# Deeper buffering of the expert-tile pipeline after the woven phase: four PSUM banks for turned rows, three for expert outputs, and a one-tile longer lead on ScalarE, VectorE and TensorE

A Trainium2 kernel in raw Bass, reviewed for correctness before it was run.

## The reference

~~~python
import numpy as np
import jax
import jax.numpy as jnp
def _softmax(x, axis=-1):
    return jax.nn.softmax(x, axis=axis)
def _gelu(x):
    return jax.nn.gelu(x, approximate=True)
def _silu(x):
    return jax.nn.silu(x)
def _sigmoid(x):
    return jax.nn.sigmoid(x)
def _layernorm(x, axis=-1, eps=1e-05):
    m = jnp.mean(x, axis=axis, keepdims=True)
    v = jnp.var(x, axis=axis, keepdims=True)
    return (x - m) / jnp.sqrt(v + eps)
def _scatter_add(tgt, idx, src, axis=0):
    return tgt.at[idx].add(src)
def _segment_sum(src, seg, n):
    return jax.ops.segment_sum(src, seg, n)
kernel_name = 'mk_adj_ffn_d1_adj_r2_02df37'
def setup_inputs(seed: int=0):
    np.random.seed(seed)
    _w = jnp.asarray
    def _rec_inputs():
        import jax
        import jax.numpy as jnp
        _gk = jax.random.key(seed)
        x = -0.0002928 + 1 * jax.random.normal(jax.random.fold_in(_gk, 1), (128, 128, 256), jnp.float32)
        _a = jax.random.bernoulli(jax.random.fold_in(_gk, 2), 0.03125, (128, 128, 128))
        _a = jnp.logical_or(_a, jnp.swapaxes(_a, -1, -2))
        _a = jnp.logical_or(_a, jnp.eye(128, dtype=bool))
        _af = _a.astype(jnp.float32)
        _af = _af * jax.random.uniform(jax.random.fold_in(_gk, 3), (128, 128, 128), jnp.float32, 0.05, 1)
        adj = _af
        return (x, adj)
    x, adj = _rec_inputs()
    def _L0_gnn_setup():
        import jax, jax.numpy as jnp
        import numpy as np
        B, N, DIN, DOUT, K = (4, 1024, 256, 256, 3)
        key = jax.random.key(seed)
        ks = jax.random.split(key, 8)
        X = jax.random.normal(ks[0], (B, N, DIN), dtype=jnp.float32)
        A = jax.random.uniform(ks[1], (B, N, N), dtype=jnp.float32)
        Wv = jax.random.normal(ks[2], (DIN, DOUT), dtype=jnp.float32) * 0.02
        bv = jax.random.normal(ks[3], (DOUT,), dtype=jnp.float32) * 0.02
        aw = jax.random.normal(ks[4], (2 * DOUT, 1), dtype=jnp.float32) * 0.05
        ab = jax.random.normal(ks[5], (1,), dtype=jnp.float32) * 0.05
        Wk = jax.random.normal(ks[6], (K, DIN, DOUT), dtype=jnp.float32) * 0.02
        bk = jax.random.normal(ks[7], (K, DOUT), dtype=jnp.float32) * 0.02
        return {'X': X, 'A': A, 'Wv': Wv, 'bv': bv, 'aw': aw, 'ab': ab, 'Wk': Wk, 'bk': bk}
    _L0_gnn_all = _L0_gnn_setup()
    _L0_gnn_in = {k: v for k, v in _L0_gnn_all.items() if k in ('Wv', 'bv', 'aw', 'ab', 'Wk', 'bk')}
    del _L0_gnn_all
    def _L0_ffn_setup():
        import jax, jax.numpy as jnp
        import numpy as np
        CAPACITY_FACTOR = 1.2
        key = jax.random.key(seed)
        k1, k2, k3 = jax.random.split(key, 3)
        B, S, D, E = (8, 2048, 256, 16)
        x = jax.random.normal(k1, (B, S, D), dtype=jnp.float32)
        switch_w = jax.random.normal(k2, (E, D), dtype=jnp.float32) * 0.02
        switch_b = jnp.zeros((E,), dtype=jnp.float32)
        expert_w = jax.random.normal(k3, (E, D, D), dtype=jnp.float32) * 0.02
        expert_b = jnp.zeros((E, D), dtype=jnp.float32)
        return {'x': x, 'switch_w': switch_w, 'switch_b': switch_b, 'expert_w': expert_w, 'expert_b': expert_b}
    _L0_ffn_all = _L0_ffn_setup()
    _L0_ffn_in = {k: v for k, v in _L0_ffn_all.items() if k in ('switch_w', 'switch_b', 'expert_w', 'expert_b')}
    del _L0_ffn_all
    return {'x': x, 'adj': adj, 'L0_gnn_Wv': _L0_gnn_in['Wv'], 'L0_gnn_bv': _L0_gnn_in['bv'], 'L0_gnn_aw': _L0_gnn_in['aw'], 'L0_gnn_ab': _L0_gnn_in['ab'], 'L0_gnn_Wk': _L0_gnn_in['Wk'], 'L0_gnn_bk': _L0_gnn_in['bk'], 'L0_ffn_switch_w': _L0_ffn_in['switch_w'], 'L0_ffn_switch_b': _L0_ffn_in['switch_b'], 'L0_ffn_expert_w': _L0_ffn_in['expert_w'], 'L0_ffn_expert_b': _L0_ffn_in['expert_b']}
def reference(x, adj, L0_gnn_Wv, L0_gnn_bv, L0_gnn_aw, L0_gnn_ab, L0_gnn_Wk, L0_gnn_bk, L0_ffn_switch_w, L0_ffn_switch_b, L0_ffn_expert_w, L0_ffn_expert_b):
    import jax
    import jax.numpy as jnp
    def _L0_gnn_ref(X, A, Wv, bv, aw, ab, Wk, bk):
        import jax, jax.numpy as jnp
        import numpy as np
        B, N, DIN, DOUT, K = (4, 1024, 256, 256, 3)
        d = Wv.shape[1]
        Xw = X @ Wv + bv
        sj = Xw @ aw[:d, 0]
        si = Xw @ aw[d:, 0]
        e = jax.nn.leaky_relu(sj[:, None, :] + si[:, :, None] + ab[0], negative_slope=0.2)
        alpha_matrix = A * jnp.exp(e)
        transition = alpha_matrix / (jnp.sum(alpha_matrix, axis=-1, keepdims=True) + 1e-12)
        H = jnp.zeros(X.shape[:-1] + (d,), dtype=X.dtype)
        Xk = X
        for k in range(Wk.shape[0]):
            H = H + Xk @ Wk[k] + bk[k]
            Xk = jnp.einsum('bij,bjd->bid', transition, Xk)
        return jax.nn.relu(H)
    def _L0_ffn_ref(x, switch_w, switch_b, expert_w, expert_b):
        import jax, jax.numpy as jnp
        import numpy as np
        CAPACITY_FACTOR = 1.2
        B, S, D = x.shape
        E = switch_w.shape[0]
        N = B * S
        xf = x.reshape(N, D)
        logits = xf @ switch_w.T + switch_b
        probs = jax.nn.softmax(logits, axis=-1)
        route_probs = jnp.max(probs, axis=-1)
        routes = jnp.argmax(probs, axis=-1)
        oh = jax.nn.one_hot(routes, E, dtype=jnp.int32)
        pos = jnp.take_along_axis(jnp.cumsum(oh, axis=0), routes[:, None], axis=1)[:, 0] - 1
        capacity = int(CAPACITY_FACTOR * N / E)
        keep = pos < capacity
        buf = jnp.zeros((E, capacity, D), dtype=xf.dtype).at[routes, pos].set(xf)
        y = jnp.einsum('ecd,efd->ecf', buf, expert_w) + expert_b[:, None, :]
        gathered = y[routes, jnp.minimum(pos, capacity - 1)]
        out = jnp.where(keep[:, None], gathered, xf) * route_probs[:, None]
        return out.reshape(B, S, D)
    x = x + _L0_gnn_ref(_layernorm(x, axis=-1), adj, L0_gnn_Wv, L0_gnn_bv, L0_gnn_aw, L0_gnn_ab, L0_gnn_Wk, L0_gnn_bk)
    x = x + _L0_ffn_ref(_layernorm(x, axis=-1), L0_ffn_switch_w, L0_ffn_switch_b, L0_ffn_expert_w, L0_ffn_expert_b)
    return x
_drawn_inputs = setup_inputs
def setup_inputs(seed=0):
    import zlib
    import numpy as np
    out = dict(_drawn_inputs(seed))
    spreads = {'L0_ffn_switch_b': (0.0, 0.1), 'L0_ffn_expert_b': (0.0, 0.772)}
    factors = {'L0_gnn_Wv': 3.259, 'L0_gnn_bv': 8.0, 'L0_gnn_aw': 3.327}
    for name, (base, spread) in spreads.items():
        noise = np.random.default_rng([zlib.crc32(name.encode()), seed]).standard_normal(out[name].shape)
        drawn = base * np.exp(spread * noise) if base else spread * noise
        out[name] = jnp.asarray(drawn.astype(out[name].dtype))
    for name, factor in factors.items():
        out[name] = (out[name] * factor).astype(out[name].dtype)
    return out
~~~

## The kernel before

This version passed the check below.

Parts that the change does not touch are left out, as marked.

~~~python
from contextlib import ExitStack
import concourse.bass as bass
from concourse import mybir
P = 128
ALU = mybir.AluOpType
ACT = mybir.ActivationFunctionType
F32 = mybir.dt.float32
F32R = mybir.dt.float32r
BF16 = mybir.dt.bfloat16
U32 = mybir.dt.uint32
I32 = mybir.dt.int32
AX_X = mybir.AxisListType.X
EPS = 1e-5
ROW_EPS = 1e-12
SLOPE = 0.2
CAPACITY_FACTOR = 1.2
BODY = 16
G = 4
FILL_AT = 1
NOWHERE = 1.0e6
LAG_X1 = 2
LAG_XFT = 3
LAG_ROUTE = 7
LAG_OUT = 10
LEAD_STATS = 7
LEAD_X0 = 2
LEAD_XT = 1
FIRST_STEP = 4
LAG_TILE = 16
def graph_then_experts(nc, x, adj, WvT, bv, aw, ab, Wk, bk, swT, sb_, ewT, eb, out):
    B, N, D = x.shape
    KT = D // P
    E = swT.shape[1]
    TOK = B * N
    CAP = int(CAPACITY_FACTOR * TOK / E)
    TILES = P * E
    TOP = E * CAP + E - 1
    ROWS = E * (P + CAP)
    TILE_U = E * P
    ROW = D + 4
    NMR, RSTD, PROB, TOKEN = D, D + 1, D + 2, D + 3
    NV = 4
    W0C = D + NV
    PASSES = B // BODY
    RB, RI, RY = 4, 8, 8
    EPP = 2
    NB = BODY // G
    NG = B // G
    WOVEN = B + 1 - FIRST_STEP * G - LAG_TILE
    STEPPED = (NG - FIRST_STEP) * G
    LASTS = 2 * E - 1
    NT = STEPPED + LASTS
    assert N == P and Wk.shape[0] == 3 and B % BODY == 0 and G == 4
    rowbuf = nc.dram_tensor("rowbuf", [ROWS, ROW], F32, kind="Internal").ap()
    parts = nc.dram_tensor("parts", [2, E, D], F32R, kind="Internal").ap()
    with ExitStack() as ctx:
        def sb(name, shape, dt=F32):
            return ctx.enter_context(nc.sbuf_tensor(name, shape, dt))
        def psum(name):
            return ctx.enter_context(nc.psum_tensor(name, [P, 512], F32))
        def sem(name):
            return ctx.enter_context(nc.semaphore(name))
        ps_z0 = [psum("ps_z0a"), psum("ps_z0b")]
        ps_z12 = [psum("ps_z12a"), psum("ps_z12b")]
        ps_xt = psum("ps_xt")
        ps_t = psum("ps_t")
        ps_lg = [psum("ps_lga"), psum("ps_lgb")]
        ps_set = ps_lg[1]
        ps_log, ps_tile = ps_lg
        ps_bx = [*ps_z12, ps_tile]
        ps_by = ps_z0
        ident = sb("ident", [P, P])
        onesf = sb("onesf", [P, P])
        steps_bf = sb("steps_bf", [P, P], BF16)
        before_bf = sb("before_bf", [P, P], BF16)
        two_ones = sb("two_ones", [P, P], F32R)
        rev = sb("rev", [P, G, E])
        swb = sb("swb", [P, E])
        sw = sb("sw", [P, KT, E])
        lent = sb("lent", [P, RY, D])
        wvt = lent[:, 4:4 + KT, :]
        awt = sb("awt", [P, 2, KT])
        bvt = sb("bvt", [P, KT])
        bvb = lent[:, 6, :].rearrange("p (t m) -> p t m", t=KT)
        abt = sb("abt", [P, 1])
        first = sb("first", [P, G])
        cvec = sb("cvec", [P, NV])
        csum = sb("csum", [P, 2])
        cjs = sb("cjs", [P, 2])
# ... lines 90 to 118 left out
        x0 = sb("x0", [P, RB, D])
        xth = sb("xth", [P, RB, D], F32R)
        xtl = sb("xtl", [P, RB, D], F32R)
        svs = sb("svs", [P, 2, NV])
        e1 = sb("e1", [P, 2, N])
# ... lines 124 to 240 left out
        s_xft = sem("s_xft")
        s_xfe = sem("s_xfe")
        s_log = sem("s_log")
        s_lgr = sem("s_lgr")
        s_ro = sem("s_ro")
        s_df = sem("s_df")
# ... lines 247 to 260 left out
        b_xt = sem("b_xt")
        b_hi = sem("b_hi")
        b_lo = sem("b_lo")
        b_y = sem("b_y")
        b_fin = sem("b_fin")
        b_sc = [sem(f"b_sc{r}") for r in range(RY)]
        RO1, RO2 = 4, 8
# ... lines 268 to 276 left out
        def valid(it, rel):
            return not isinstance(it, int) or 0 <= it * BODY + rel < B
        def ge(eng, s, value):
            if not isinstance(value, int) or value > 0:
                eng.wait_ge(s, value)
        def alone(eng):
            eng.sem_inc(s_passed, 1)
        def bat(it, rel):
            return it * NB + rel // G
        def xr(i):
            return 2 + i % 2 if i < WOVEN else i % RB
        def before_in(i):
            return max((j for j in range(max(0, i - RB), i) if xr(j) == xr(i)), default=-1)
        def step_of(i):
            return min(i // G, STEPPED // G) + 1
        def woven(it, k):
            i = it * BODY + k - FIRST_STEP * G - LAG_TILE
            return i if 0 <= i < WOVEN else None
        IT, G30, G31 = PASSES - 1, BODY - 2 * G, BODY - G
        OUT_LEFT = B - LAG_OUT + 1
        fill = rin[:, RI - 1, :]
        ewh_f = ewh[:].rearrange("p e t f -> p (e t f)")
        ewl_f = ewl[:].rearrange("p e t f -> p (e t f)")
        ewr_f = ewr[:].rearrange("p e t f -> p (e t f)")
        EW = KT * D
        def piece_at(it, k):
            m = it * BODY + k - 1
            return m if 0 <= m < E * KT else None
        def piece(w, m):
            return w[:, m * D:(m + 1) * D]
        def staged(m):
            return ewr_f[:, m % (EPP * KT) * D:(m % (EPP * KT) + 1) * D]
        @block.sync
        def _(sp):
            xd = x.rearrange("(c g) n d -> c n g d", g=G)
            ad = adj.rearrange("(c g) n m -> c n g m", g=G)
            outd = out.rearrange("(c g) n d -> c n g d", g=G)
# ... lines 314 to 349 left out
            def load_tiles(i, m):
# ... lines 351 to 353 left out
                for i, first in zip(range(i, i + m), firsts):
                    if i >= RI:
                        sp.wait_ge(b_fin, i - RI + 1)
                    sp.dma_start(rin[:, i % RI, :], rowbuf[bass.ds(first, P, E), :]).then_inc(d_row[i % RI], 16)
            def load_step(c):
# ... lines 359 to 361 left out
                if c >= FIRST_STEP:
                    sp.wait_ge(s_tab, c - FIRST_STEP + 1)
                    load_tiles((c - FIRST_STEP) * G, G)
            for c in range(NG + 1):
                if c >= 3:
                    load_step(c - 3)
                if c == 0:
                    load_expert(2)
                if 2 * c + 3 < E:
                    load_expert(2 * c + 3)
                if c + NB < NG:
                    sp.wait_ge(s_x1, (c + 1) * G)
                    load(c + NB, c % NB)
# ... lines 375 to 382 left out
            store(NG - 1)
            sp.wait_ge(s_tab, NG - FIRST_STEP + 1)
            for i in range(STEPPED, NT, G):
                load_tiles(i, min(G, NT - i))
            for par in range(2):
                sp.wait_ge(d_out[par], 16 * (B // G // 2))
            for r in range(RY):
                sp.wait_ge(b_sc[r], 16 * len(range(r, NT, RY)))
        @block.gpsimd
        def _(pool):
# ... lines 393 to 476 left out
            def scatter(i):
                c = min(i // G + FIRST_STEP, NG - 1)
                if i % G == 0 and i <= STEPPED - G:
# ... lines 480 to 482 left out
                    pool.wait_ge(d_out[c % 2], 16 * (c // 2 + 1))
                pool.wait_ge(b_fin, i + 1)
                pool.indirect_dma_start(
                    out=out.rearrange("g n d -> (g n) d"),
# ... lines 487 to 512 left out
            tokens(IT, G30)
            pool.wait_ge(s_slot, NG - 1)
            row_scatter(IT, G30)
            row_scatter(IT, G30 + 1)
# ... lines 517 to 521 left out
            scatter(WOVEN)
            pool.wait_ge(s_slot, NG)
            for g in range(G31, BODY):
                row_scatter(IT, g)
# ... lines 526 to 528 left out
        def _(act):
# ... lines 530 to 535 left out
            def slot_fn(it, k):
# ... lines 537 to 542 left out
                if valid(it, g):
                    act.wait_ge(s_x0t, it * BODY + g + 1)
                    act.copy(xth[:, g % 2, :], ps_xt[:, 0:D]).then_inc(s_x0h, 1)
                if valid(it, gx):
                    turned_rows(it, gx)
                g = k - 1
                if valid(it, g):
                    act.wait_ge(s_tt, it * BODY + g + 1)
                    act.copy(tt[:, g % 2, :], ps_t[:, P:2 * P]).then_inc(s_tte, 1)
                go = k - LAG_OUT
                if valid(it, go):
                    default_rows(it, go)
                if valid(it, g):
                    act.wait_ge(s_tz2, it * BODY + g + 1)
                    act.copy(z1[:, g % 2, :], ps_z12[g % 2][:, D:2 * D]).then_inc(s_z1, 1)
                i = woven(it, k)
                if i is not None:
                    high(i)
                g = k
                if valid(it, g):
# ... lines 563 to 567 left out
                    act.wait_ge(s_z12, it * BODY + g + 1)
                    act.copy(z2[:, g % 2, :], ps_z12[g % 2][:, 0:D]).then_inc(s_z2, 1)
                g = k - LAG_X1 - G + 1
                if g % G == 0 and valid(it, g):
                    row_moments(it, g)
                g = k + LEAD_STATS - G
                if g % G == 0 and valid(it, g):
                    q = g // G % 2
                    act.wait_ge(s_mv1, it * BODY + g + G)
                    act.mul(nm1[:, q, :], mv1[:, q * G:(q + 1) * G, 0], -1.0)
                    act.add(ve1[:, q, :], mv1[:, q * G:(q + 1) * G, 1], EPS).then_inc(s_ve1, 1)
                g = k - LAG_ROUTE
                if g % G == 0 and valid(it, g):
                    exponentials(it, g)
                m = piece_at(it, k + 1)
                if m is not None:
                    act.wait_ge(d_ew[m // KT % EPP], 16 * (m // KT // EPP + 1))
                    act.copy(piece(ewh_f, m), staged(m)).then_inc(s_ewh, 1)
                i = woven(it, k + 1)
                if i is not None:
                    norm(i)
            def turned_rows(it, g):
                act.wait_ge(s_xft, it * BODY + g + 1)
                act.copy(xft[:], ps_xt[:, D:2 * D]).then_inc(s_xfe, 1)
            def default_rows(it, g):
                b2 = g // G % 2
# ... lines 594 to 598 left out
                               bias=oc[:, b2, j:j + 1], scale=oa[:, b2, j:j + 1]).then_inc(s_odw, 1)
            def row_moments(it, g):
                q = g // G % 2
                act.wait_ge(s_mv2, it * BODY + g + G)
                act.mul(nm2[:, q, :], mv2[:, q * G:(q + 1) * G, 0], -1.0)
                act.add(ve2[:, q, :], mv2[:, q * G:(q + 1) * G, 1], EPS).then_inc(s_ve2, 1)
            def exponentials(it, g):
                act.wait_ge(s_df, bat(it, g) + 1)
                act.activation(ex[:], df[:], ACT.Exp).then_inc(s_ex, 1)
            def norm(i):
                act.wait_ge(d_row[i % RI], 16 * (i // RI + 1))
                ge(act, b_xt, before_in(i) + 1)
                if i == WOVEN:
                    act.wait_ge(s_x0t, B)
                act.activation(x0[:, xr(i), :], rin[:, i % RI, 0:D], ACT.Identity, bias=rin[:, i % RI, NMR:NMR + 1],
                               scale=rin[:, i % RI, RSTD:RSTD + 1]).then_inc(b_xf, 1)
            def high(i):
                act.wait_ge(b_xt, i + 1)
                src = ps_tile if i < WOVEN else ps_bx[i % 3]
                act.copy(xth[:, xr(i), :], src[:, 0:D]).then_inc(b_hi, 1)
            def tile(i):
                if i + 1 < NT:
                    high(i + 1)
                if i + 3 < NT:
                    norm(i + 3)
            def first_moments(lo, signal):
                act.wait_ge(s_mv1, lo + 2)
                act.mul(nm1[:, 0, lo:lo + 2], mv1[:, lo:lo + 2, 0], -1.0)
                act.add(ve1[:, 0, lo:lo + 2], mv1[:, lo:lo + 2, 1], EPS).then_inc(signal, 1)
            first_moments(0, s_ve0)
            act.wait_ge(d_w12, 32)
            for kt in range(KT):
                act.copy(w12h[:, kt, :], w12r[:, kt, :]).then_inc(s_wh, 1)
            slot_fn(0, -LEAD_XT)
            first_moments(2, s_ve1)
            phase_a(act, slot_fn, 0, 1)
            turned_rows(IT, BODY - 2)
            norm(WOVEN)
            norm(WOVEN + 1)
            turned_rows(IT, BODY - 1)
            row_moments(IT, G31)
            high(WOVEN)
            default_rows(IT, OUT_LEFT - IT * BODY)
            norm(WOVEN + 2)
            high(WOVEN + 1)
            exponentials(IT, G31)
            high(WOVEN + 2)
            default_rows(IT, G30)
            norm(WOVEN + 3)
            default_rows(IT, G30 + 1)
            norm(WOVEN + 4)
            for i in range(WOVEN + 2, NT):
                tile(i)
                g = G30 + 2 + i - WOVEN - 2
                if g < BODY:
                    default_rows(IT, g)
        @block.vector
        def _(dve):
            vc = [0]
            def link(ins):
                vc[0] += 1
                ins.then_inc(s_vc, 1)
                dve.wait_ge(s_vc, vc[0])
            def remainders():
                for kt in range(KT):
                    dve.wait_ge(s_wh, kt + 1)
                    dve.tensor_tensor(w12l[:, kt, :], w12r[:, kt, :], w12h[:, kt, :].bitcast(F32),
                                      ALU.subtract).then_inc(s_w12l, 1)
            def attention_columns():
                dve.wait_ge(d_w0, 16)
# ... lines 669 to 674 left out
            def attention_constants():
                dve.tensor_tensor(w0l[:], w0r, w0h[:].bitcast(F32), ALU.subtract).then_inc(s_w0l, 1)
                dve.wait_ge(s_pe1, 1)
                link(dve.tensor_copy(cjs[:], ps_z0[1][:, 0:2]))
                link(dve.tensor_tensor(csum[:, 0:1], cjs[:, 0:1], cjs[:, 1:2], ALU.add))
                link(dve.tensor_tensor(cvec[:, 1:2], csum[:, 0:1], abt[:], ALU.add))
# ... lines 681 to 686 left out
            def expert_biases(it, k):
                if isinstance(it, int) and it == 0 and k == 0:
                    dve.wait_ge(d_eb, 16)
                    dve.tensor_copy(ebh[:], ebr[:]).then_inc(s_eb, 1)
                if isinstance(it, int) and it == 0 and k == 1:
                    dve.wait_ge(s_eb, 1)
                    dve.tensor_tensor(ebl[:], ebr[:], ebh[:].bitcast(F32), ALU.subtract).then_inc(s_eb, 1)
            def slot_fn(it, k):
                def n(rel):
                    return it * BODY + rel + 1
                def step(lag):
                    c, rest = divmod(it * BODY + k - lag, G)
                    return c if rest == 0 and FIRST_STEP <= c < NG - 1 else None
                counts, chooses = step(LAG_ROUTE + 3), step(LAG_ROUTE + 4)
                names, advances = step(LAG_ROUTE + 5), step(LAG_ROUTE + 6)
                gr = k - LAG_ROUTE
                gp = gr - 1
                routes = gr % G == 0 and valid(it, gr)
                places = gp % G == 0 and valid(it, gp)
                gf = gp - 1
                completes = gf % G == 0 and valid(it, gf)
                g = k - LAG_X1
                if valid(it, g):
# ... lines 710 to 723 left out
                if valid(it, g):
                    dve.wait_ge(s_x0h, n(g))
                    if valid(it, k - LAG_XFT):
                        dve.wait_ge(s_xfe, n(k - LAG_XFT))
                    dve.tensor_tensor(xtl[:, g % 2, :], ps_xt[:, 0:D], xth[:, g % 2, :].bitcast(F32),
                                      ALU.subtract).then_inc(s_x0l, 1)
# ... lines 730 to 753 left out
                if valid(it, g):
                    dve.wait_ge(s_z0, n(g))
                    dve.tensor_tensor(svs[:, g % 2, :], ps_z0[g % 2][:, D:W0C], cvec[:], ALU.add).then_inc(s_sv, 1)
                if counts is not None:
                    running(counts)
# ... lines 759 to 841 left out
            def biased_sum(it, g):
# ... lines 843 to 845 left out
                ge(dve, s_x1, it * BODY + g - 1)
                dve.tensor_tensor(hb[:, g % 2, :], ps_z0[g % 2][:, 0:D], bias[:], ALU.add).then_inc(s_hb, 1)
            def residual(it, g):
                r = g % BODY
# ... lines 850 to 862 left out
            NRO = 11
# ... lines 864 to 872 left out
            def scaled_logits(it, g):
# ... lines 874 to 877 left out
                dve.tensor_tensor(lg[:], per_expert(ps_log[:, g // G % 2 * G * E:(g // G % 2 + 1) * G * E]),
                                  over_experts(rows[:, r:r + G, RSTD]), ALU.mult).then_inc(s_lgr, 1)
            def add_bias(it, g):
                b = bat(it, g)
                if b == 0:
                    dve.wait_ge(d_r, 32)
                dve.wait_ge(s_lgr, b + 1)
                dve.tensor_tensor(lg[:], lg[:], swb[:].rearrange("p (o e) -> p o e", o=1).to_broadcast([P, G, E]),
                                  ALU.add).then_inc(s_lgb, 1)
# ... lines 887 to 949 left out
            NPK = 13
# ... lines 951 to 988 left out
            def tile_rows(c):
                after(c, 8)
                i = (c - FIRST_STEP) * G
                with nc.allow_low_precision(reason="whole numbers, summed in float32 and below 2**24"):
                    dve.tensor_reduce(tab_row[:, i:i + G], pick[:, 0:G, :], AX_X, ALU.add).then_inc(s_pick, 1)
            def tile_bounds(c):
# ... lines 995 to 1010 left out
            def last_step(c):
# ... lines 1012 to 1024 left out
                advanced(c)
            def last_tiles(turn):
                def link(n, ins):
                    ins.then_inc(s_pick, 1)
                    after(NG, n)
                count = count_of(NG - 1)
                if turn == 0:
                    after(NG, 0)
                    link(1, dve.scalar_tensor_tensor(left[:], count, float(TOP), done[:], ALU.min, ALU.subtract))
                    link(2, dve.tensor_scalar(left[:], left[:], float(TILE_U - E), None, ALU.add))
                    link(3, dve.tensor_scalar(full[:, 1:1 + E], left[:], -TILE_U, None, ALU.bitwise_and))
                    link(4, dve.tensor_tensor_scan(upto[:], ones_e[:], full[:], 0.0, ALU.mult, ALU.add))
                if turn == 1:
                    link(5, dve.tensor_tensor(start[:, 0:E], done[:], upto[:, 0:E], ALU.subtract))
                    link(6, dve.tensor_tensor(rise[:], start[:, 0:E], start[:, 1:1 + E], ALU.subtract))
                    link(7, dve.tensor_tensor(past, by_expert(upto[:, 1:1 + E], LASTS), by_tile(nth[:], LASTS),
                                              ALU.is_gt))
                if turn == 2:
                    link(8, dve.tensor_tensor(pick, step_u[:], by_expert(rise[:], LASTS), ALU.add))
                    link(9, dve.tensor_tensor(pick, pick, past, ALU.mult))
                if turn == 3:
                    link(10, dve.tensor_reduce(base[:], pick, AX_X, ALU.add))
                    link(11, dve.tensor_tensor(kept[:, 0:E], count, most[:], ALU.min))
                    link(12, dve.tensor_tensor(fall[:], kept[:, 0:E], kept[:, 1:1 + E], ALU.subtract))
                if turn == 4:
                    link(13, dve.tensor_tensor(pick, past, by_expert(fall[:], LASTS), ALU.mult))
                    link(14, dve.tensor_reduce(stop[:], pick, AX_X, ALU.add))
                if turn == 5:
                    link(15, dve.scalar_tensor_tensor(tab_row[:, STEPPED:NT], base[:], float(TOP), stop[:], ALU.min, ALU.min))
                    link(16, dve.tensor_tensor(over[:], base[:], stop[:], ALU.subtract))
                    link(17, dve.tensor_scalar(mask[:], over[:], p16[:, 0:1], float(TOK), ALU.subtract, ALU.mult))
                    dve.tensor_scalar(tab_exp[:, STEPPED:NT], tab_row[:, STEPPED:NT], E - 1, None,
                                      ALU.bitwise_and).then_inc(s_tab, 1)
            def low(i):
                dve.wait_ge(b_hi, i + 1)
                src = ps_tile if i < WOVEN else ps_bx[i % 3]
                dve.tensor_tensor(xtl[:, xr(i), :], src[:, 0:D], xth[:, xr(i), :].bitcast(F32),
                                  ALU.subtract).then_inc(b_lo, 1)
            def finish(i):
                c, r = i % RY, i % RI
                src = ps_tile[:, D:2 * D] if i < WOVEN else ps_by[i % 2][:, 0:D]
                dve.wait_ge(b_y, i + 1)
                ge(dve, b_sc[c], 16 * (i // RY))
                if i < STEPPED:
                    dve.tensor_copy(tok[:, c:c + 1], rin[:, r, TOKEN:ROW])
                else:
                    dve.tensor_tensor(tok[:, c:c + 1], rin[:, r, TOKEN:ROW], mask[:, i - STEPPED:i - STEPPED + 1],
                                      ALU.max)
                dve.scalar_tensor_tensor(yo[:, c, :], src, rin[:, r, PROB:PROB + 1],
                                         rin[:, r, 0:D], ALU.mult, ALU.add).then_inc(b_fin, 1)
            def tile(i):
                if i + 1 < NT:
                    low(i + 1)
                finish(i)
            dve.wait_ge(s_pc, 11)
            for g in range(G):
                input_stats(0, g)
                input_moments(0, g)
            remainders()
            dve.wait_ge(d_v, 16 * 4)
            for t in range(KT):
                link(dve.tensor_scalar(bvb[:, t, :], onesf[:], bvt[:, t:t + 1], None, ALU.mult))
            attention_columns()
            slot_fn(0, -LEAD_XT)
            attention_constants()
            slot_fn(0, 0)
            hop_biases()
            phase_a(dve, slot_fn, 1, 1)
            c = NG - 2
            norm_field(IT, G30)
            dropped(IT, G30)
# ... lines 1096 to 1105 left out
            running(c)
            low(WOVEN)
            starts(c)
            passed(c)
# ... lines 1110 to 1121 left out
            reached(c)
            limits(c)
            one_hot(IT, G31)
            advanced(c)
            low(WOVEN + 1)
            sum_probs(IT, G31)
            probability(IT, G31)
            finish(WOVEN)
            low(WOVEN + 2)
            positions(IT, G31)
            own_positions(IT, G31)
            own_rows(IT, G31)
            norm_field(IT, G31)
            dropped(IT, G31)
            default_factors(IT, G31)
            row_of_token(IT, G31)
            finish(WOVEN + 1)
            last_step(NG - 1)
            for i in range(WOVEN + 2, NT):
                tile(i)
                if i < WOVEN + 8:
                    last_tiles(i - WOVEN - 2)
        @block.tensor
        def _(pe):
            def fillers(n, bank):
                for _ in range(n):
                    pe.matmul(bank[:, 0:P], ident[:], ident[:], start=True, stop=True, skip_group_check=True)
            def product(psum_out, part, lhs_h, lhs_l, rhs_h, rhs_l, start=False, stop=False):
                return pe.matmul(psum_out, lhs_l if part == 2 else lhs_h, rhs_l if part == 1 else rhs_h,
                                 start=start, stop=stop, skip_group_check=True)
            PARTS = [(part, t) for part in range(3) for t in range(KT)]
            def slot_fn(it, k):
                def n(rel):
                    return it * BODY + rel + 1
                c = k % 2
                def times_w(psum_out, w_h, w_l, steps, stop):
                    for part, t in steps:
                        ts = slice(t * P, (t + 1) * P)
                        mm = product(psum_out, part, xth[:, c, ts], xtl[:, c, ts], w_h[:, t, :], w_l[:, t, :],
                                     start=(part == 0 and t == 0), stop=stop and (part, t) == PARTS[-1])
                    return mm
                gx = k - LAG_XFT
                g = k + LEAD_XT
                if valid(it, k):
                    pe.wait_ge(s_x0l, n(k))
                if valid(it, gx - 1):
                    pe.wait_ge(s_xfe, n(gx - 1))
                if valid(it, gx):
                    turned_rows(it, gx)
                if valid(it, g):
                    pe.wait_ge(s_x0, n(g))
                    for t in range(KT):
                        mm = pe.transpose(ps_xt[:, t * P:(t + 1) * P], x0[:, g % 2, t * P:(t + 1) * P], ident[:])
                    mm.then_inc(s_x0t, 1)
                if it * BODY + k == -LEAD_XT:
# ... lines 1177 to 1180 left out
                if it * BODY + k == -LEAD_XT:
                    c = 0
                    times_w(ps_z12[0][:], w12h, w12l, PARTS[:3], False)
                if valid(it, k) and it * BODY + k > 0:
                    if valid(it, k - 2):
                        pe.wait_ge(s_z1, n(k - 2))
                    times_w(ps_z12[c][:], w12h, w12l, PARTS[:3], False)
                g = k - 1
                d = g % 2
                if valid(it, g):
                    pe.wait_ge(s_tm, n(g))
                    gr = k - LAG_ROUTE - 2
                    if gr % G == 0 and valid(it, gr):
                        pe.wait_ge(s_pos, bat(it, gr) + 1)
                    pe.transpose(ps_t[:, P:2 * P], tm[:, d, :], ident[:]).then_inc(s_tt, 1)
                if valid(it, k):
                    if valid(it, k - 2):
                        pe.wait_ge(s_hb, n(k - 2))
                    if it * BODY + k == 0:
                        pe.wait_ge(s_w0l, 1)
                    times_w(ps_z0[c][:, 0:W0C], w0h, w0l, PARTS, True).then_inc(s_z0, 1)
                if valid(it, g):
                    pe.wait_ge(s_tte, n(g))
                    pe.wait_ge(s_z2, n(g))
                    pe.matmul(ps_z12[d][:, D:2 * D], tt[:, d, :], z2[:, d, :], start=False, stop=True,
                              skip_group_check=True).then_inc(s_tz2, 1)
                i = woven(it, k)
                if i is not None:
                    turn(i)
                gr = k - LAG_ROUTE - 1
                if gr % G == 0 and valid(it, gr):
                    counts(it, gr, not valid(it, g))
                if valid(it, k):
                    if it * BODY + k == 0:
                        pe.wait_ge(s_w12l, KT)
                    times_w(ps_z12[c][:], w12h, w12l, PARTS[3:4], False)
                    pe.wait_ge(s_sv, n(k))
                    pe.transpose(ps_t[:, 0:P], svs[:, c, 0:1].to_broadcast([P, P]), ident[:]).then_inc(s_st, 1)
                    times_w(ps_z12[c][:], w12h, w12l, PARTS[4:], True).then_inc(s_z12, 1)
                if valid(it, gx):
                    logits(it, gx)
                if valid(it, g):
                    pe.wait_ge(s_z1, n(g))
                    pe.matmul(ps_z0[d][:, 0:D], tt[:, d, :], z1[:, d, :], start=False, stop=True,
                              skip_group_check=True).then_inc(s_tz1, 1)
                if it * BODY + k == 1:
                    pe.wait_ge(d_r, 32)
                    for t in range(KT):
                        mm = pe.matmul(ps_log[:, 2 * G * E:2 * G * E + E], onesf[:], sw[:, t, :],
                                       start=(t == 0), stop=(t == KT - 1))
                    mm.then_inc(s_sws, 1)
# ... lines 1232 to 1236 left out
            def turned_rows(it, g):
                ge(pe, s_xfe, it * BODY + g)
                pe.wait_ge(s_x1, it * BODY + g + 1)
                for t in range(KT):
                    mm = pe.transpose(ps_xt[:, D + t * P:D + (t + 1) * P], rows[:, g % BODY, t * P:(t + 1) * P],
                                      ident[:])
                mm.then_inc(s_xft, 1)
            def logits(it, g):
                j = g % G
                b2 = g // G % 2
                pe.wait_ge(s_xfe, it * BODY + g + 1)
                if it * BODY + g == 0:
                    pe.wait_ge(s_swc, 1)
                if j == 0:
                    ge(pe, s_lgr, bat(it, g))
                for t in range(KT):
                    mm = pe.matmul(ps_log[:, (b2 * G + j) * E:(b2 * G + j + 1) * E], xft[:, t * P:(t + 1) * P],
                                   swc[:, t, :], start=(t == 0), stop=(t == KT - 1), skip_group_check=True)
                if j == G - 1:
                    mm.then_inc(s_log, 1)
            def counts(it, g, alone_in_bank):
                pe.wait_ge(s_oh, bat(it, g) + 1)
                if alone_in_bank:
                    pe.wait_ge(s_pos, bat(it, g))
                ohf = oh[:, g // G % 2].rearrange("p g e -> p (g e)")
                o = 2 * P
                for sh in range(1, G + 1):
                    pe.matmul(ps_t[:, o + sh * E:o + (G + 1) * E], steps_bf[:], ohf[:, 0:(G + 1 - sh) * E],
                              start=(sh == 1), stop=False, skip_group_check=True)
                pe.matmul(ps_t[:, o:o + G * E], before_bf[:], ohf, start=False, stop=True,
                          skip_group_check=True).then_inc(s_pre, 1)
            def turn(i):
                if i < WOVEN:
                    ge(pe, b_fin, i)
                else:
                    pe.wait_ge(b_lo, i - 2)
                if i == WOVEN:
                    pe.wait_ge(s_z1, B)
                if WOVEN <= i < WOVEN + 3 and i % 3 == 2:
                    pe.wait_ge(b_fin, WOVEN)
                pe.wait_ge(b_xf, i + 1)
                dst = ps_tile if i < WOVEN else ps_bx[i % 3]
                for t in range(KT):
                    mm = pe.transpose(dst[:, t * P:(t + 1) * P], x0[:, xr(i), t * P:(t + 1) * P], ident[:])
                mm.then_inc(b_xt, 1)
            at = {}
            def experts_of(i, m):
                pe.wait_ge(s_tab, step_of(i))
                _, at_i = nc.values_load_multi_w_load_instructions(
                    tab_exp[0:1, i:i + m], [mybir.EngineType.PE], min_val=0, max_val=E - 1,
                    skip_runtime_bounds_check_because="VectorE makes each entry by an AND with E - 1")
                for j in range(m):
                    at[i + j] = at_i[j]
            def expert(i):
                if i == 0:
                    pe.wait_ge(d_ebp, 48)
                    pe.wait_ge(s_ewl, E * KT)
                if i == WOVEN:
                    pe.wait_ge(s_hb, B)
                if i >= WOVEN + 2:
                    pe.wait_ge(b_fin, i - 1)
                if i < WOVEN and i % G == 0:
                    experts_of(i, G)
                e = at.pop(i)
                pe.wait_ge(b_lo, i + 1)
                y = ps_tile[:, D:2 * D] if i < WOVEN else ps_by[i % 2][:, 0:D]
                c = xr(i)
                for part, t in PARTS:
                    if WOVEN - 1 <= i < NT - 1 and i + 1 not in at and (part, t) == PARTS[1]:
                        experts_of(i + 1, 1)
                    ts = slice(t * P, (t + 1) * P)
                    w = bass.ds(e * EW + t * D, D)
                    product(y, part, xth[:, c, ts], xtl[:, c, ts], ewh_f[:, w], ewl_f[:, w],
                            start=(part == 0 and t == 0))
                pe.matmul(y, two_ones[:], ebp[:, bass.ds(e * D, D)], start=False, stop=True,
                          skip_group_check=True).then_inc(b_y, 1)
            def tile(i):
                expert(i)
                if i + 2 < NT:
                    turn(i + 2)
                if i == WOVEN:
                    fillers(5, ps_z0[0])
                    counts(IT, G31, True)
            pe.wait_ge(s_id, 1)
            fillers(20, ps_t)
            pe.wait_ge(d_v, 16 * 4)
            for kt in range(KT):
                for t in range(KT):
                    mm = pe.matmul(ps_set[:, 2 * kt:2 * kt + 2], wvt[:, t, kt * P:(kt + 1) * P], awt[:, :, t],
                                   start=(t == 0), stop=(t == KT - 1))
            mm.then_inc(s_pe0, 1)
            slot_fn(0, -LEAD_XT)
            pe.wait_ge(s_vc, KT)
            for t in range(KT):
                mm = pe.matmul(ps_z0[1][:, 0:2], bvb[:, t, :], awt[:, :, t],
                               start=(t == 0), stop=(t == KT - 1))
            mm.then_inc(s_pe1, 1)
            phase_a(pe, slot_fn, 0, 1)
            logits(IT, BODY - 2)
            pe.wait_ge(s_hb, B - 1)
            fillers(3, ps_z0[0])
            turned_rows(IT, BODY - 1)
            turn(WOVEN)
            fillers(3, ps_z0[0])
            turn(WOVEN + 1)
            logits(IT, BODY - 1)
            fillers(1, ps_z0[0])
            for i in range(WOVEN, NT):
                tile(i)
def kernel(x, adj, L0_gnn_Wv, L0_gnn_bv, L0_gnn_aw, L0_gnn_ab, L0_gnn_Wk, L0_gnn_bk, L0_ffn_switch_w,
# ... lines 1347 to 1359 left out
    for name, a in ins.items():
        a = np.ascontiguousarray(a)
        arrays[f"in_{name}"] = a
        args.append(nc.dram_tensor(f"in_{name}", a.shape, mybir.dt.from_np(a.dtype), kind="ExternalInput").ap())
    out = nc.dram_tensor("out_0", list(x.shape), mybir.dt.float32, kind="ExternalOutput").ap()
    graph_then_experts(nc, *args, out)
    r = run_bass_kernel_spmd(nc, [arrays], core_ids=[0])
    return r.results[0]["out_0"]
~~~

## The change

After the graph phase ends, several PSUM banks that it held become free. The change gives them to the remaining expert tiles, so that turned rows rotate over four banks and expert outputs over three. TensorE then turns rows three tiles ahead, ScalarE splits two tiles ahead and normalises four ahead, and VectorE forms the low part two ahead. The aim is fewer stalls of TensorE between consecutive expert products.

~~~diff
--- before.py
+++ after.py
@@ -66,10 +66,10 @@
         ps_t = psum("ps_t")
         ps_lg = [psum("ps_lga"), psum("ps_lgb")]
         ps_set = ps_lg[1]
         ps_log, ps_tile = ps_lg
-        ps_bx = [*ps_z12, ps_tile]
-        ps_by = ps_z0
+        ps_bx = [ps_xt, ps_z12[1], ps_tile, ps_z12[0]]
+        ps_by = [ps_z0[1], ps_z0[0], ps_log]
         ident = sb("ident", [P, P])
         onesf = sb("onesf", [P, P])
         steps_bf = sb("steps_bf", [P, P], BF16)
         before_bf = sb("before_bf", [P, P], BF16)
@@ -291,8 +291,12 @@
             return min(i // G, STEPPED // G) + 1
         def woven(it, k):
             i = it * BODY + k - FIRST_STEP * G - LAG_TILE
             return i if 0 <= i < WOVEN else None
+        def rows_bank(i):
+            return ps_tile if i < WOVEN else ps_bx[i % 4]
+        def out_of(i):
+            return ps_tile[:, D:2 * D] if i < WOVEN else ps_by[(i - WOVEN) % 3][:, 0:D]
         IT, G30, G31 = PASSES - 1, BODY - 2 * G, BODY - G
         OUT_LEFT = B - LAG_OUT + 1
         fill = rin[:, RI - 1, :]
         ewh_f = ewh[:].rearrange("p e t f -> p (e t f)")
@@ -613,15 +617,14 @@
                 act.activation(x0[:, xr(i), :], rin[:, i % RI, 0:D], ACT.Identity, bias=rin[:, i % RI, NMR:NMR + 1],
                                scale=rin[:, i % RI, RSTD:RSTD + 1]).then_inc(b_xf, 1)
             def high(i):
                 act.wait_ge(b_xt, i + 1)
-                src = ps_tile if i < WOVEN else ps_bx[i % 3]
-                act.copy(xth[:, xr(i), :], src[:, 0:D]).then_inc(b_hi, 1)
+                act.copy(xth[:, xr(i), :], rows_bank(i)[:, 0:D]).then_inc(b_hi, 1)
             def tile(i):
-                if i + 1 < NT:
-                    high(i + 1)
-                if i + 3 < NT:
-                    norm(i + 3)
+                if i + 2 < NT:
+                    high(i + 2)
+                if i + 4 < NT:
+                    norm(i + 4)
             def first_moments(lo, signal):
                 act.wait_ge(s_mv1, lo + 2)
                 act.mul(nm1[:, 0, lo:lo + 2], mv1[:, lo:lo + 2, 0], -1.0)
                 act.add(ve1[:, 0, lo:lo + 2], mv1[:, lo:lo + 2, 1], EPS).then_inc(signal, 1)
@@ -646,8 +649,10 @@
             default_rows(IT, G30)
             norm(WOVEN + 3)
             default_rows(IT, G30 + 1)
             norm(WOVEN + 4)
+            high(WOVEN + 3)
+            norm(WOVEN + 5)
             for i in range(WOVEN + 2, NT):
                 tile(i)
                 g = G30 + 2 + i - WOVEN - 2
                 if g < BODY:
@@ -1056,14 +1061,13 @@
                     dve.tensor_scalar(tab_exp[:, STEPPED:NT], tab_row[:, STEPPED:NT], E - 1, None,
                                       ALU.bitwise_and).then_inc(s_tab, 1)
             def low(i):
                 dve.wait_ge(b_hi, i + 1)
-                src = ps_tile if i < WOVEN else ps_bx[i % 3]
-                dve.tensor_tensor(xtl[:, xr(i), :], src[:, 0:D], xth[:, xr(i), :].bitcast(F32),
+                dve.tensor_tensor(xtl[:, xr(i), :], rows_bank(i)[:, 0:D], xth[:, xr(i), :].bitcast(F32),
                                   ALU.subtract).then_inc(b_lo, 1)
             def finish(i):
                 c, r = i % RY, i % RI
-                src = ps_tile[:, D:2 * D] if i < WOVEN else ps_by[i % 2][:, 0:D]
+                src = out_of(i)
                 dve.wait_ge(b_y, i + 1)
                 ge(dve, b_sc[c], 16 * (i // RY))
                 if i < STEPPED:
                     dve.tensor_copy(tok[:, c:c + 1], rin[:, r, TOKEN:ROW])
@@ -1072,10 +1076,10 @@
                                       ALU.max)
                 dve.scalar_tensor_tensor(yo[:, c, :], src, rin[:, r, PROB:PROB + 1],
                                          rin[:, r, 0:D], ALU.mult, ALU.add).then_inc(b_fin, 1)
             def tile(i):
-                if i + 1 < NT:
-                    low(i + 1)
+                if i + 2 < NT:
+                    low(i + 2)
                 finish(i)
             dve.wait_ge(s_pc, 11)
             for g in range(G):
                 input_stats(0, g)
@@ -1136,8 +1140,9 @@
             default_factors(IT, G31)
             row_of_token(IT, G31)
             finish(WOVEN + 1)
             last_step(NG - 1)
+            low(WOVEN + 3)
             for i in range(WOVEN + 2, NT):
                 tile(i)
                 if i < WOVEN + 8:
                     last_tiles(i - WOVEN - 2)
@@ -1268,15 +1273,17 @@
             def turn(i):
                 if i < WOVEN:
                     ge(pe, b_fin, i)
                 else:
-                    pe.wait_ge(b_lo, i - 2)
+                    pe.wait_ge(b_lo, i - 3)
                 if i == WOVEN:
                     pe.wait_ge(s_z1, B)
-                if WOVEN <= i < WOVEN + 3 and i % 3 == 2:
+                if i == WOVEN + 1:
                     pe.wait_ge(b_fin, WOVEN)
+                if i == WOVEN + 3:
+                    pe.wait_ge(s_xfe, B)
                 pe.wait_ge(b_xf, i + 1)
-                dst = ps_tile if i < WOVEN else ps_bx[i % 3]
+                dst = rows_bank(i)
                 for t in range(KT):
                     mm = pe.transpose(dst[:, t * P:(t + 1) * P], x0[:, xr(i), t * P:(t + 1) * P], ident[:])
                 mm.then_inc(b_xt, 1)
             at = {}
@@ -1292,15 +1299,17 @@
                     pe.wait_ge(d_ebp, 48)
                     pe.wait_ge(s_ewl, E * KT)
                 if i == WOVEN:
                     pe.wait_ge(s_hb, B)
-                if i >= WOVEN + 2:
-                    pe.wait_ge(b_fin, i - 1)
+                if i == WOVEN + 2:
+                    pe.wait_ge(s_lgr, NG)
+                if i >= WOVEN + 3:
+                    pe.wait_ge(b_fin, i - 2)
                 if i < WOVEN and i % G == 0:
                     experts_of(i, G)
                 e = at.pop(i)
                 pe.wait_ge(b_lo, i + 1)
-                y = ps_tile[:, D:2 * D] if i < WOVEN else ps_by[i % 2][:, 0:D]
+                y = out_of(i)
                 c = xr(i)
                 for part, t in PARTS:
                     if WOVEN - 1 <= i < NT - 1 and i + 1 not in at and (part, t) == PARTS[1]:
                         experts_of(i + 1, 1)
@@ -1311,10 +1320,12 @@
                 pe.matmul(y, two_ones[:], ebp[:, bass.ds(e * D, D)], start=False, stop=True,
                           skip_group_check=True).then_inc(b_y, 1)
             def tile(i):
                 expert(i)
-                if i + 2 < NT:
+                if i <= WOVEN + 1:
                     turn(i + 2)
+                if i > WOVEN and i + 3 < NT:
+                    turn(i + 3)
                 if i == WOVEN:
                     fillers(5, ps_z0[0])
                     counts(IT, G31, True)
             pe.wait_ge(s_id, 1)
~~~

## The check

The check is the build for the chip, then a run in the instruction-level simulator with its race detector on. The run must end, and the outputs must be finite and agree with the reference within bounds. The ways it can end:

A. it passes
B. a data race: two accesses to the same memory (SBUF, PSUM or DRAM) that nothing orders, a PSUM bank conflict among them
C. a semaphore race: a wait that different increments can meet, or an increment or clear that is not ordered with a wait and can change what the wait sees
D. deadlock or hang: instructions wait on each other for ever, whether the build finds the cycle, the simulator stops, or the run times out
E. NaN or inf turns up in an output or on the way
F. wrong values: finite, but they differ from the reference by more than the check allows
G. a read of memory that was never written or still holds another tile's data, or an access out of bounds
H. the build refuses the kernel: no space, an operand or instruction that the hardware rules do not allow, or a check of the builder such as low-precision accumulation
I. the chip stops the program with an error

## The review, before the run

The numbers used are B=128, NG=32, WOVEN=97, STEPPED=112, NT=143 and RB=4. Step c loads tiles 4(c-4) to 4(c-4)+3.

**Row banks.** Tiles 97, 98, 99, 100 and 101 use `ps_z12[1]`, `ps_tile`, `ps_z12[0]`, `ps_xt` and `ps_z12[1]`.
- From tile 101, `pe.wait_ge(b_lo, i - 3)` means `low(i-4)` is done. That read follows `high(i-4)`, so the bank is free.
- First uses are covered. Both `ps_z12` banks wait for `s_z1 >= B`, `ps_tile` for `b_fin >= WOVEN`, and `ps_xt` for `s_xfe >= B`. Earlier reads of `ps_xt[:, 0:D]` were already awaited through `s_x0l`. Safe.

**Output banks.** Tiles 97, 98, 99 and 100 use `ps_z0[1]`, `ps_z0[0]`, `ps_log` and `ps_z0[1]`.
- `b_fin >= i - 2` means `finish(i-3)` is done, which suits three banks.
- `ps_log` waits for `s_lgr >= NG`, one increment per batch, and the last `logits` precedes the tile loop on TensorE. Safe.
- The fillers still go to `ps_z0[0]`, ahead of `expert(98)` in TensorE order.
- Each product opens its bank with `start`, and no other group is open there. The PSUM page of the Trainium skill says such a start clears the written bits of the whole bank, which does no harm here.

**x0, xth, xtl.**
- `norm(i)` waits for the turn of `before_in(i)`.
- `high(i)` follows `turn(i)`, which TensorE issues after `expert(i-3)`, so `expert(i-4)` has left its slots. `low(i)` follows `high(i)`. Safe.

**Trip counts.**
- Turns: 97 and 98 before the loop, 99 in `tile(97)`, 100 and 101 in `tile(98)`, then one per tile up to 142.
- Highs: 97 to 100, then 101 to 142. Norms: 97 to 102, then 103 to 142. Lows: 97 to 100, then 101 to 142. No tile is missed or repeated.

**Queue order on ScalarE: the least trusted place.** The loop still runs `tile(i)` and then `default_rows(IT, g)`, with `g = G30 + 2 + i - WOVEN - 2`. The norm inside `tile` has moved one tile earlier.
- Before: `tile(100)` did `norm(103)`, then `default_rows` of graph 123, and `norm(104)` came in `tile(101)`.
- Now: `tile(100)` does `high(102)`, `norm(104)`, and only then `default_rows` of graph 123.

`norm(104)` waits on `d_row[0]` for tile 104. SyncE loads that tile in `load_step(30)`. Graph 123 is the last row of output batch 30, so `store(30)` cannot be issued until its `s_odw` increment.

If SyncE issues `store(30)` before `load_step(30)`, a cycle closes. ScalarE waits at `norm(104)` for the load, and SyncE waits at the store for `default_rows` of graph 123, which sits behind `norm(104)` in ScalarE's in-order stream.

The SyncE lines that decide this are left out, but what is shown points to that order.
- The loop runs over `range(NG + 1)` and an explicit `store(NG - 1)` follows it. That fits in-loop stores ending at `store(30)`, for instance a `store(c - 2)`.
- `load_step(c - 3)` ends at 29 in that loop, so `load_step(30)` comes after it.
- `load_step` also does something for c below FIRST_STEP in its hidden lines, and a store would fit there too.
- In steady state batch c's default rows finish at slot 4c+13 and the norm of its first tile comes at 4c+15. The old tail kept this order exactly, and the new tail reverses it.

VectorE and TensorE do not break the cycle. `turn(104)` needs `norm(104)`, and `default_rows` of graph 123 has no other issuer.

**Other load order.** Tiles 100 to 103 need at most batch 29's store, and graph 119's `default_rows` precedes `norm(100)`. Tiles 108 to 111 appear to load before `store(NG - 1)`. Tiles 112 onward need `last_tiles(5)`, which VectorE reaches after `low(106)` and `finish(104)`. That needs no later norm. No cycle there.

**Numerics and operands.** The arithmetic, shapes and dtypes are unchanged.

The only suspicion not closed by a shown line is the store before the load on SyncE.

Chances: A 29, B 4, C 1, D 61, E 1, F 2, G 1, H 1, I 0.

Forecast: D.

## The result

The version deadlocked.

~~~text
DeadlockException: Deadlock detected!
simulate(): machine quiescent with 10 timeline(s) still parked — deadlock:
  core 0 I-1157: parked on SemWait { wait: SyncWait { sync_type: semaphore, id: 184, ant_name: Some("s_odw"), wait_mode: sem_ge_imm, wait_value: Some(124), wait_reg: None }, receive_overhead_ns: 0 }
  core 0 I-12010: parked on SemWait { wait: SyncWait { sync_type: semaphore, id: 200, ant_name: Some("b_hi"), wait_mode: sem_ge_imm, wait_value: Some(104), wait_reg: None }, receive_overhead_ns: 7 }
  core 0 I-12012: parked on DeviceAcquire { device: Engine { engine: DVE, component: WAIT_STAGE }, role: OTHER, parts: DeviceParts { mask: 65535, mode: 0 } }
  core 0 I-20806: parked on DeviceAcquire { device: Engine { engine: PE, component: WAIT_STAGE }, role: OTHER, parts: DeviceParts { mask: 65535, mode: 0 } }
  core 0 I-20806: parked on SemWait { wait: SyncWait { sync_type: semaphore, id: 198, ant_name: Some("b_xf"), wait_mode: sem_ge_imm, wait_value: Some(105), wait_reg: None }, receive_overhead_ns: 29 }
  core 0 I-20807: parked on DeviceAcquire { device: Engine { engine: PE, component: WAIT_STAGE }, role: OTHER, parts: DeviceParts { mask: 65535, mode: 0 } }
  core 0 I-20809: parked on DeviceAcquire { device: Engine { engine: PE, component: WAIT_STAGE }, role: OTHER, parts: DeviceParts { mask: 65535, mode: 0 } }
  core 0 I-2631: parked on SemWait { wait: SyncWait { sync_type: semaphore, id: 203, ant_name: Some("b_fin"), wait_mode: sem_ge_imm, wait_value: Some(102), wait_reg: None }, receive_overhead_ns: 8 }
  core 0 I-5540: parked on SemWait { wait: SyncWait { sync_type: semaphore, id: 190, ant_name: Some("d_row0"), wait_mode: sem_ge_imm, wait_value: Some(224), wait_reg: None }, receive_overhead_ns: 4 }
  Core 0: SP waits for ACT, ACT waits for SP.
  Core 0: SP is stuck at I-1157 (DMACopy, kernel.py:353): s_odw (Sem184) is 123 and must be >= 124. ACT I-5542 (Activation, kernel.py:602) would add 1, but comes 2 instructions after I-5540, where ACT is stuck; 4 more instructions would add to it.
  Core 0: ACT is stuck at I-5540 (EventSemaphore, just before kernel.py:617): d_row0 (Sem190) is 208 and must be >= 224. SP I-1174 (DMACopy, kernel.py:361) would add 16, but comes 4 instructions after I-1157, where SP is stuck; 4 more instructions would add to it.
  Core 0: DVE is stuck at I-12010 (TensorTensor, kernel.py:1065): b_hi (Sem200) is 103 and must be >= 104. ACT I-5544 (TensorCopy, kernel.py:621) would add 1, but comes 3 instructions after I-5540, where ACT is stuck; 39 more instructions would add to it.
[cut]
~~~

## The repair

A later version passed the same check. Against the failing version:

~~~diff
--- before.py
+++ after.py
@@ -645,24 +645,25 @@
             norm(WOVEN + 2)
             high(WOVEN + 1)
             exponentials(IT, G31)
             high(WOVEN + 2)
             default_rows(IT, G30)
             norm(WOVEN + 3)
             default_rows(IT, G30 + 1)
             norm(WOVEN + 4)
             high(WOVEN + 3)
+            default_rows(IT, G30 + 2)
             norm(WOVEN + 5)
             for i in range(WOVEN + 2, NT):
-                tile(i)
-                g = G30 + 2 + i - WOVEN - 2
+                g = G30 + 3 + i - WOVEN - 2
                 if g < BODY:
                     default_rows(IT, g)
+                tile(i)
         @block.vector
         def _(dve):
             vc = [0]
             def link(ins):
                 vc[0] += 1
                 ins.then_inc(s_vc, 1)
                 dve.wait_ge(s_vc, vc[0])
             def remainders():
                 for kt in range(KT):
~~~

## Why

**Counts.** WOVEN = 128 + 1 - 16 - 16 = 97 and IT·BODY = 112. So G30 = 8 is graph 120, and graph 123 is the last of output batch 30. Step 30 loads tiles (30 - 4)·4 = 104 to 107.

**The lines.** On ScalarE the change replaced `norm(i + 3)` by `norm(i + 4)` inside `tile`, and added `norm(WOVEN + 5)` before the loop. The loop still ran `tile(i)` first and `default_rows(IT, g)` second, with `g = G30 + 2 + i - WOVEN - 2`.

ScalarE's stream in the failing version:
- before the loop: rows of graphs 120 and 121, and norms up to tile 102;
- trip i = 99: `high(101)`, `norm(103)`, rows of graph 122;
- trip i = 100: `high(102)`, `norm(104)`, then rows of graph 123.

In the version before, trip i = 100 did `norm(103)` and then graph 123. `norm(104)` came one trip later.

**The waits.**
- `norm(104)` waits on `d_row[104 % 8]` for 16·(104 // 8 + 1) = 224. The message shows `d_row0` at 208, so tile 104 has not arrived. Its five remaining additions (tiles 104, 112, 120, 128 and 136) match "would add 16" plus "4 more instructions".
- SP is stuck at I-1157, waiting for `s_odw` >= 124 = 4·31, which is all rows of batches 0 to 30. The value is 123, so graphs 0 to 122 are done. Graph 123 plus graphs 124 to 127 are the one and "4 more" that would add.

**Code order.**
- On SP, I-1157 comes first and I-1174, the load of tile 104, comes 4 instructions later.
- On ScalarE, `norm(104)` (I-5540) comes first and the rows of graph 123 (I-5542) come 2 instructions later.
- SP holds the load behind its wait for graph 123. ScalarE holds graph 123 behind its wait for the load. Neither can move.

The others are downstream. VectorE waits in `low(103)` for a `high` that ScalarE reaches later. TensorE waits in `turn(104)` for `b_xf` >= 105. The `b_fin` >= 102 wait needs `finish(101)`, which VectorE issues after `low(103)`.

**The repair.** It makes two moves. `default_rows(IT, G30 + 2)` goes before `norm(WOVEN + 5)`, with the loop's `g` advanced by one. Inside the loop, `default_rows` goes before `tile(i)`. Trip i = 99 now issues graph 123 before `norm(103)`, so it also precedes `norm(104)`. That removes the cycle rather than hiding it, because every row that SP's store of batch 30 waits for now comes before ScalarE's wait for tile 104. The last row, graph 127, moves to trip i = 103, ahead of `norm(107)`.

By code order either move alone puts graph 123 ahead of `norm(104)`. Reordering alone issues it at the start of trip i = 100. The shift alone issues it at the end of trip i = 99. Neither was run alone.

The bank rotations, `rows_bank`, `out_of`, and the changed waits on VectorE and TensorE are untouched by the repair and play no part.

**Not settled.** Apart from `store(NG - 1)`, the lines that call the store on SP are not printed, so the place of the call for batch 30 is unknown. The message gives the line of its DMA, kernel.py:353, and shows that it precedes the load. That I-1157 is the store of batch 30 is inferred from its being a DMACopy and from its count of 124.

## On a chip

Yes, a chip would be expected to hang here (not run), because the cycle lies in the instruction order and the semaphore waits. The Trainium skill's "DMA: Bandwidth & Descriptors" says a DMA's semaphore wait is held on the issuing sequencer, and "Debugging Trainium Hangs" lists an unsatisfiable set of semaphore waits as a cause of hangs.

## The review in hindsight

The review chose D and named the cycle that occurred, down to tile 104 and graph 123. The deciding step was writing out ScalarE's tail before and after: "Now: `tile(100)` does `high(102)`, `norm(104)`, and only then `default_rows` of graph 123." It then asked what the load of tile 104 itself has to wait behind.

The SyncE half depended on lines that are left out. The review argued for it from the printed loop bounds and from the steady-state order, rows at slot 4c+13 against the norm at 4c+15, and said openly that this was the unclosed point. The message confirms that the store of batch 30 precedes the load of tile 104 on SP.

Its statements that the banks and output buffers were safe agree with the repair, which leaves them all unchanged and passes.

## What to carry to other kernels

When a change makes an engine run further ahead, moving a wait earlier in its stream is as risky as reusing a buffer sooner. For each wait moved up, list the signals this engine now issues after it, and check whether the engine that feeds the wait needs one of them first. Compare the order at the hand-written tail, with real tile numbers, against the order in the previous version. Raising the lead of one call in a loop while leaving its neighbours in place can reverse an order that the other engine's queue relies on.
